# A change to a kernel

A Trainium2 kernel in Tile for eight cores. Each change is traced through the code before it is run; then its result is given, and at the end why.

## The inputs

From the reference program:

~~~python
kernel_name = 'mk_flamingo_gated_d1_seqx_r4_7d5304'
~~~

The reference program's inputs, by name, type and shape, before any split over the cores:

~~~text
x: bfloat16 [16, 128, 256]
ctx_1024: bfloat16 [16, 128, 256]
g_xattn: bfloat16 [1]
g_ffn: bfloat16 [1]
L0_xattn_Wq: bfloat16 [256, 256]
L0_xattn_Wk: bfloat16 [256, 256]
L0_xattn_Wv: bfloat16 [256, 256]
L0_xattn_Wo: bfloat16 [256, 256]
L0_xattn_bo: bfloat16 [256]
L0_ffn_controller: bfloat16 [256, 32, 4]
L0_ffn_f1: bfloat16 [256, 32, 4, 32]
L0_ffn_bias: bfloat16 [32, 4, 32]
L0_ffn_f2: bfloat16 [32, 4, 32, 256]
~~~

## The kernel

This version passes the check below.

~~~python
from contextlib import ExitStack
import ml_dtypes
import numpy as np
from concourse import bass, mybir
from concourse.libnrt import get_dma_mask_from_physical, logical_to_physical_core_id
BF = mybir.dt.bfloat16
F32 = mybir.dt.float32
ALU = mybir.AluOpType
ACTF = mybir.ActivationFunctionType
AX = mybir.AxisListType
NEG = -1e30
def input_shard_spec():
    a = ("core_a", "core_b", "hbm")
    return {"x": (a, None, None), "ctx_1024": (a, None, None)}
def _consts():
    p = np.arange(128)
    q = np.arange(128)
    c2 = {}
    es_of = (p // 32) * 8 + (p % 32) % 8
    rep = np.zeros((128, 4, 128))
    for s in range(4):
        rep[s * 32 + es_of, s, p] = 1.0
    c2["rep"] = rep.reshape(128, 512)
    c2["gx"] = (((p % 32) // 8)[:, None] == (q // 32)[None, :]).astype(np.float32)
    t3 = np.zeros((128, 32), np.float32)
    rest = np.linspace(0.0, 1e-6, 32, dtype=np.float32)
    for k in range(3):
        part = rest.astype(ml_dtypes.bfloat16).astype(np.float32)
        t3[k] = part
        rest = rest - part
    c2["tie"] = t3
    return c2
def _pack(c):
    offs, o = {}, 0
    for k in c:
        offs[k] = (o, o + c[k].shape[1])
        o += c[k].shape[1]
    return np.concatenate(list(c.values()), axis=1).astype(np.float32).astype(ml_dtypes.bfloat16), offs, o
def kernel(tc, ins, outs):
    nc = tc.nc
    out = outs[0]
    c2 = _consts()
    a2, o2, n2 = _pack(c2)
    d2 = nc.inline_tensor(a2, name="cst2")
    with ExitStack() as es:
        sb = es.enter_context(tc.sbuf_pool(name="sb", bufs=1))
        wk = es.enter_context(tc.sbuf_pool(name="wk", bufs=2))
        ps = es.enter_context(tc.psum_pool(name="ps", bufs=2))
        es.enter_context(tc.manual_schedule())
        banks = {k: [f"{k}0", f"{k}1"] for k in "ABCm"}
        def pt(tag, shape, dt=F32):
            t = banks[tag].pop(0)
            banks[tag].append(t)
            return ps.tile(shape, dt, name=f"p{t}", tag=t, bufs=1)
        x_sb = sb.tile([128, 2, 256], BF, name="x_sb")
        ctx_sb = sb.tile([128, 2, 256], BF, name="ctx_sb")
        wn = {k: sb.tile([128, 2, 256], BF, name=f"{k}_n") for k in ("Wq", "Wk")}
        wT = {k: sb.tile([128, 2, 256], BF, name=f"{k}_T") for k in ("Wv", "Wo")}
        cs2 = sb.tile([128, n2], BF, name="cs2")
        ctl = sb.tile([128, 2, 128], BF, name="ctl")
        bnp = sb.tile([128, 128], BF, name="bnp")
        g2 = sb.tile([128, 2], BF, name="g2")
        bop = sb.tile([128, 256], BF, name="bop")
        f1 = sb.tile([128, 2, 4096], BF, name="f1_sb")
        f2 = sb.tile([128, 32, 256], BF, name="f2_sb")
        dma = nc.sync.dma_start
        warm = sb.tile([128, 512], BF, name="warm")
        nc.vector.memset(warm[:], 0.0)
        nc.vector.memset(bnp[:], 0.0)
        nc.vector.memset(bop[:], 0.0)
        def wload(k):
            dma(out=wn[k][:], in_=ins[f"L0_xattn_{k}"][:, :].rearrange("(a p) d -> p a d", p=128))
        nc.scalar.preload_act_table_set("natural_log_exp_and_others")
        dma(out=x_sb[:, 0, :], in_=ins["x"][0, :, :])
        wload("Wk")
        dma(out=x_sb[:, 1, :], in_=ins["x"][1, :, :])
        dma(out=ctx_sb[:], in_=ins["ctx_1024"][:, :, :].rearrange("b t d -> t b d"))
        wload("Wq")
        for k in ("Wv", "Wo"):
            nc.sync.dma_start_transpose(out=wT[k][:], in_=ins[f"L0_xattn_{k}"][:, :])
        dma(out=g2[:, 0:1], in_=ins["g_xattn"][:].unsqueeze(0).to_broadcast([128, 1]))
        dma(out=g2[:, 1:2], in_=ins["g_ffn"][:].unsqueeze(0).to_broadcast([128, 1]))
        dma(out=bnp[0:32, :], in_=ins["L0_ffn_bias"][:, :, :].rearrange("e s f -> (e s f)").rearrange("(b p) -> b p", p=128))
        dma(out=bop[0:1, :], in_=ins["L0_xattn_bo"][:].unsqueeze(0))
        dma(out=cs2[:], in_=d2[:, :])
        dma(out=ctl[:], in_=ins["L0_ffn_controller"][:, :, :].rearrange("(a p) e s -> p a (e s)", p=128))
        f1r = ins["L0_ffn_f1"][:, :, :, :].rearrange("(a p) e s f -> p a (e s f)", p=128)
        f2r = ins["L0_ffn_f2"][:, :, :, :].rearrange("e s f d -> (e s f) d").rearrange("(b p) d -> p b d", p=128)
        for h in range(4):
            dma(out=f1[:, :, 1024 * h : 1024 * h + 1024], in_=f1r[:, :, 1024 * h : 1024 * h + 1024])
        for a, z in ((0, 8), (8, 14), (14, 20), (20, 26), (26, 32)):
            dma(out=f2[:, a:z, :], in_=f2r[:, a:z, :])
        def C(k):
            a, b = o2[k]
            return cs2[:, a:b]
        W4 = {}
        for k in ("Wk", "Wq"):
            W4[k] = sb.tile([128, 2, 16, 32], BF, name=f"{k}_4")
            nc.vector.memset(W4[k][:, :, :, 16:32], 0.0)
        epst = sb.tile([128, 1], F32, name="epst")
        nc.gpsimd.memset(epst[:], 1e-5)
        ones = sb.tile([128, 128], BF, name="ones")
        nc.gpsimd.memset(ones[:], 1.0)
        ident_t = sb.tile([128, 128], BF, name="ident")
        nc.gpsimd.affine_select(
            out=ident_t[:], in_=ones[:], pattern=[[-1, 128]], compare_op=ALU.is_equal, fill=0.0, base=0, channel_multiplier=1
        )
        ident = ident_t[:]
        mqk = sb.tile([128, 128], BF, name="mqk")
        nc.gpsimd.affine_select(
            out=mqk[:], in_=warm[:, 0:128], pattern=[[-1, 128]], compare_op=ALU.is_ge, fill=NEG, base=0, channel_multiplier=1
        )
        mkq = sb.tile([128, 128], BF, name="mkq")
        nc.gpsimd.affine_select(
            out=mkq[:], in_=warm[:, 0:128], pattern=[[1, 128]], compare_op=ALU.is_ge, fill=NEG, base=0, channel_multiplier=-1
        )
        nmx, ibd, pmX = [], [], []
        for n in ("nmx0", "nmx1"):
            t = sb.tile([128, 4, 128], BF, name=n)
            nc.gpsimd.memset(t[:], 0.0)
            nmx.append(t)
        vaug = sb.tile([128, 2, 16, 17], BF, name="vaug")
        nc.gpsimd.memset(vaug[:, :, :, 16:17], 1.0)
        every = [sb.tile([128, 8, 256], BF, name=f"every{b}") for b in range(2)]
        onesrow = sb.tile([128, 1], F32, name="onesrow")
        nc.vector.tensor_reduce(out=onesrow[:], in_=ident_t[:, 16::32], axis=AX.X, op=ALU.max)
        def ln_stats(src):
            st = wk.tile([128, 6], F32, name="st")
            nc.vector.bn_stats(out=st[:], in_=src)
            mv = wk.tile([128, 2], F32, name="mv")
            nc.vector.bn_aggr(out=mv[:], in_=st[:])
            return mv
        def ln_rstd(mv):
            ve = wk.tile([128, 1], F32, name="ve")
            nc.scalar.activation(out=ve[:], in_=mv[:, 1:2], func=ACTF.Ln, bias=epst[:])
            rs = wk.tile([128, 1], F32, name="rs")
            nc.scalar.activation(out=rs[:], in_=ve[:], func=ACTF.Exp, scale=-0.5)
            return mv, rs
        def ln_norm(src, dst, mv, rs):
            nc.vector.tensor_scalar(
                out=dst, in0=src, scalar1=mv[:, 0:1], scalar2=rs[:], op0=ALU.subtract, op1=ALU.mult
            )
        T = {}
        causal = {"S": mqk, "ST": mkq}
        def fill(tag, n, cols=512):
            w = pt(tag, [128, 512])
            for _ in range(n):
                nc.tensor.matmul(out=w[:, 0:cols], lhsT=warm[:, 0:128], rhs=warm[:, 0:cols], start=True, stop=True, skip_group_check=True)
        def masks(key, b, slots, tag):
            for i in slots:
                T[key, b, i] = pt(tag, [128, 4, 128])
                nc.tensor.matmul(
                    out=T[key, b, i][:],
                    lhsT=ident,
                    rhs=causal[key][:].unsqueeze(1).to_broadcast([128, 4, 128]),
                    start=True,
                    stop=False,
                    skip_group_check=True,
                )
        xln = sb.tile([128, 2, 256], BF, name="xln")
        kT = [sb.tile([128, 4, 128], BF, name=f"kT{b}") for b in range(2)]
        qT = [sb.tile([128, 4, 128], BF, name=f"qT{b}") for b in range(2)]
        xT = [sb.tile([128, 2, 128], BF, name=f"xT{b}") for b in range(2)]
        ctxT = [sb.tile([128, 2, 128], BF, name=f"ctxT{b}") for b in range(2)]
        copy = {"act": nc.scalar.copy, "dve": nc.vector.tensor_copy}
        def scaled(eng, o, i, g):
            if eng == "act":
                nc.scalar.activation(out=o, in_=i, func=ACTF.Identity, scale=g)
            else:
                nc.vector.tensor_scalar(out=o, in0=i, scalar1=g, scalar2=None, op0=ALU.mult)
        def wtrans(k, tag):
            for ch in range(2):
                tp = pt(tag, [128, 256], BF)
                for et in range(2):
                    nc.tensor.transpose(
                        out=tp[:, et * 128 : et * 128 + 128], in_=wn[k][:, et, ch * 128 : ch * 128 + 128], identity=ident
                    )
                copy["dve" if ch else "act"](out=W4[k][:, ch, :, 0:16], in_=tp[:].rearrange("p (g r) -> p g r", r=16))
        def trans(dst, src, tag, eng):
            tp = pt(tag, [128, 2, 128], BF)
            for ch in range(2):
                nc.tensor.transpose(out=tp[:, ch, :], in_=src[:, ch * 128 : ch * 128 + 128], identity=ident)
            copy[eng](out=dst[:], in_=tp[:])
        def proj(k, src, vs, tag):
            p = pt(tag, [128, len(vs), 128])
            for n, v in enumerate(vs):
                for ch in range(2):
                    nc.tensor.matmul(
                        out=p[:, n, :],
                        lhsT=W4[k][:, ch, 4 * v : 4 * v + 4, :].rearrange("p g r -> p (g r)"),
                        rhs=src[:, ch, :],
                        start=ch == 0,
                        stop=ch == 1,
                        skip_group_check=True,
                    )
            return p
        def kproj(b, vs, tag, eng):
            p = proj("Wk", ctxT[b], vs, tag)
            o = kT[b][:, vs[0] : vs[-1] + 1, :]
            if eng == "act":
                nc.scalar.activation(out=o, in_=p[:], func=ACTF.Identity, bias=onesrow[:])
            else:
                nc.vector.tensor_scalar(out=o, in0=p[:], scalar1=onesrow[:], scalar2=None, op0=ALU.add)
        def qproj(b, vs, tag, eng):
            p = proj("Wq", xT[b], vs, tag)
            copy[eng](out=qT[b][:, vs[0] : vs[-1] + 1, :], in_=p[:])
        def vproj(b):
            p = pt("m", [128, 256])
            for ch in range(2):
                nc.tensor.matmul(out=p[:], lhsT=ctxT[b][:, ch, :], rhs=wT["Wv"][:, ch, :], start=ch == 0, stop=ch == 1)
            nc.scalar.copy(out=vaug[:, b, :, 0:16], in_=p[:].rearrange("p (h d) -> p h d", h=16))
        def scores(b, slots, vs=(0, 1, 2, 3)):
            for v in vs:
                for i in slots:
                    r = slice(32 * i, 32 * i + 17)
                    nc.tensor.matmul(
                        out=T["S", b, i][:, v, :], lhsT=qT[b][r, v, :], rhs=kT[b][r, v, :], start=False, stop=True, skip_group_check=True
                    )
        def rowmax(b, i):
            nc.vector.tensor_reduce(out=nmx[b][:, :, 32 * i + 16], in_=T["S", b, i][:], axis=AX.X, op=ALU.max, negate=True)
        qT2 = [sb.tile([128, 4, 128], BF, name=f"qTm{b}") for b in range(2)]
        def addmax0(b):
            T["am", b] = pt("m", [128, 4, 128])
            nc.tensor.matmul(out=T["am", b][:], lhsT=ident, rhs=qT[b][:], start=True, stop=False, skip_group_check=True)
        def addmax(b, eng):
            p = T["am", b]
            for v in range(4):
                nc.tensor.matmul(out=p[:, v, :], lhsT=nmx[b][:, v, :], rhs=ident, start=False, stop=True, skip_group_check=True)
            copy[eng](out=qT2[b][:], in_=p[:])
        def scoresT(b, slots, bare=None):
            for i in slots:
                if ("ST", b, i) not in T:
                    T["ST", b, i] = pt(bare, [128, 4, 128])
                    T["bare", b, i] = True
            for v in range(4):
                for i in slots:
                    r = slice(32 * i, 32 * i + 17)
                    nc.tensor.matmul(
                        out=T["ST", b, i][:, v, :], lhsT=kT[b][r, v, :], rhs=qT2[b][r, v, :], start=("bare", b, i) in T, stop=True, skip_group_check=True
                    )
        def expo(b, i):
            pT = wk.tile([128, 4, 128], BF, name="pT", bufs=8)
            nc.scalar.activation(out=pT[:], in_=T["ST", b, i][:], func=ACTF.Exp, scale=0.25)
            if ("bare", b, i) in T:
                pm = wk.tile([128, 4, 128], BF, name="pm", bufs=4)
                nc.gpsimd.affine_select(
                    out=pm[:], in_=pT[:], pattern=[[0, 4], [1, 128]], compare_op=ALU.is_ge, fill=0.0, base=0, channel_multiplier=-1
                )
                pT = pm
            T["p", b, i] = pT
        def pv(b, slots):
            if ("po", b) not in T:
                T["po", b] = pt("m", [128, 16, 17])
            for i in slots:
                for v in range(4):
                    h = 4 * v + i
                    nc.tensor.matmul(
                        out=T["po", b][:, h, :], lhsT=T["p", b, i][:, v, :], rhs=vaug[:, b, h, :], start=True, stop=True, skip_group_check=True
                    )
        def o_rec(b):
            T["rec", b] = wk.tile([128, 16], F32, name="rec")
            nc.vector.reciprocal(out=T["rec", b][:], in_=T["po", b][:, :, 16])
        def o_norm(b):
            po, rec = T["po", b], T["rec", b]
            on = wk.tile([128, 16, 16], BF, name="on")
            nc.vector.tensor_tensor(
                out=on[:], in0=po[:, :, 0:16], in1=rec[:].unsqueeze(2).to_broadcast([128, 16, 16]), op=ALU.mult
            )
            T["on", b] = on[:].rearrange("p h d -> p (h d)")
        def o_trans(b, eng):
            tp = pt("C", [128, 2, 128], BF)
            for ch in range(2):
                nc.tensor.transpose(out=tp[:, ch, :], in_=T["on", b][:, ch * 128 : ch * 128 + 128], identity=ident)
            oT = wk.tile([128, 2, 128], BF, name="oT")
            scaled(eng, oT[:], tp[:], tg[:, 0:1])
            T["oT", b] = oT
        def o_bias():
            X = ps.tile([128, 2, 256], F32, name="pX", tag=banks["m"].pop(0), bufs=1)
            nc.tensor.matmul(out=X[:], lhsT=ident, rhs=x_sb[:], start=True, stop=False, skip_group_check=True)
            nc.tensor.matmul(
                out=X[:], lhsT=ones[:], rhs=bop2[:].unsqueeze(1).to_broadcast([128, 2, 256]), start=False, stop=False, skip_group_check=True
            )
            for b in range(2):
                T["x1", b] = X[:, b, :]
        def o_proj(b):
            for ch in range(2):
                nc.tensor.matmul(
                    out=T["x1", b], lhsT=T["oT", b][:, ch, :], rhs=wT["Wo"][:, ch, :], start=False, stop=ch == 1, skip_group_check=True
                )
        ob = sb.tile([128, 2, 256], BF, name="ob")
        dT = sb.tile([128, 2, 2, 2, 4, 64], BF, name="dT")
        def f_stats(b):
            T["mv", b] = ln_stats(T["x1", b])
        def f_rstd(b):
            T["mv", b] = ln_rstd(T["mv", b])
        def f_norm(b):
            xl = wk.tile([128, 256], BF, name="xl")
            ln_norm(T["x1", b], xl[:], *T["mv", b])
            T["xl", b] = xl
        def f_xlT(b):
            tp = pt("A", [128, 2, 128], BF)
            for ch in range(2):
                nc.tensor.transpose(out=tp[:, ch, :], in_=T["xl", b][:, ch * 128 : ch * 128 + 128], identity=ident)
            xlT = wk.tile([128, 2, 128], BF, name="xlT")
            nc.scalar.copy(out=xlT[:], in_=tp[:])
            T["xlT", b] = xlT
        def f_tie(b):
            pl = pt("m", [128, 4, 32])
            nc.tensor.matmul(
                out=pl[:], lhsT=ones[:], rhs=C("tie").unsqueeze(1).to_broadcast([128, 4, 32]), start=True, stop=False, skip_group_check=True
            )
            T["pl", b] = pl
        def f_logits(b):
            for ch in range(2):
                nc.tensor.matmul(
                    out=T["pl", b][:], lhsT=ctl[:, ch, :], rhs=T["xlT", b][:, ch, :], start=False, stop=ch == 1, skip_group_check=True
                )
        def f_mx(b):
            T["mx", b] = wk.tile([128, 4], F32, name="mx")
            nc.vector.tensor_reduce(out=T["mx", b][:], in_=T["pl", b][:], axis=AX.X, op=ALU.max)
        def f_eq(b):
            pl, mx = T["pl", b], T["mx", b]
            pm = pmX[b][:].rearrange("p g t -> p (g t)")
            diag = bass.AP(tensor=pm.tensor, offset=pm.offset, ap=[list(pm.ap[0]), [160, 4], [1, 32]])
            nc.vector.tensor_tensor(out=diag, in0=pl[:], in1=mx[:].unsqueeze(2).to_broadcast([128, 4, 32]), op=ALU.is_equal)
            T["diag", b] = diag
        def f_perm(b):
            pbd = wk.tile([128, 4, 128], BF, name="pbd")
            tp = pt("A", [128, 4, 128], BF)
            for g in range(4):
                nc.tensor.transpose(out=tp[:, g, :], in_=pmX[b][:, g, :], identity=ident)
            nc.vector.tensor_copy(out=pbd[:], in_=tp[:])
            T["pbd", b] = pbd
        def f_dispatch(b, hf):
            for ch in range(2):
                if b == 0 or hf == 0:
                    T["pd", ch, hf] = pt("AB"[ch], [128, 2, 4, 64])
                else:
                    T["pd", ch, hf] = T["pd", ch, 0]
                nc.tensor.matmul(
                    out=T["pd", ch, hf][:, hf, :, :],
                    lhsT=T["xl", b][:, ch * 128 : ch * 128 + 128],
                    rhs=T["pbd", b][:, :, hf * 64 : hf * 64 + 64],
                    start=True,
                    stop=True,
                    skip_group_check=True,
                )
        def f_dT(b, hf):
            for ch in range(2):
                copy["act" if ch == 0 else "dve"](out=dT[:, hf, ch, b, :, :], in_=T["pd", ch, hf][:, hf, :, :])
        def f_rep(b):
            px = pt("m", [128, 4, 128])
            rep = C("rep").rearrange("p (s r) -> p s r", s=4)
            for s in range(4):
                nc.tensor.matmul(out=px[:, s, :], lhsT=rep[:, s, :], rhs=T["diag", b], start=True, stop=True, skip_group_check=True)
            T["px", b] = px
        def f_pc(b):
            T["pc", b] = pc = wk.tile([128, 4, 128], BF, name="pc")
            nc.scalar.copy(out=pc[:], in_=T["px", b][:])
        def f_pX(b):
            pc = T["pc", b]
            pX = wk.tile([128, 4, 128], BF, name="pX")
            nc.gpsimd.tensor_tensor(out=pX[:], in0=pc[:], in1=gxt[:].unsqueeze(1).to_broadcast([128, 4, 128]), op=ALU.mult)
            T["pX", b] = pX
        def f_bias():
            for hf in range(2):
                T["pi", hf] = pt("C", [128, 2, 16, 16])
                nc.tensor.matmul(
                    out=T["pi", hf][:],
                    lhsT=bnp[:],
                    rhs=BMc[:, 16 * hf : 16 * hf + 16, :].unsqueeze(1).to_broadcast([128, 2, 16, 16]),
                    start=True,
                    stop=False,
                    skip_group_check=True,
                )
        def f_inner(b, hf, kks=range(16)):
            for kk in kks:
                k = 16 * hf + kk
                for ch in range(2):
                    nc.tensor.matmul(
                        out=T["pi", hf][:, b, kk, :].rearrange("p (g e) -> p g e", g=4),
                        lhsT=f1[:, ch, k * 128 : k * 128 + 128],
                        rhs=dT[:, hf, ch, b, :, kk * 4 : kk * 4 + 4],
                        start=False,
                        stop=ch == 1,
                        skip_group_check=True,
                    )
        def f_relu(b, hf):
            t = ibd[b][:, 8 * hf : 8 * hf + 8, :, :]
            piv = T["pi", hf][:, b, :, :].rearrange("p (a two) (g e) -> p a two g e", two=2, g=4)
            for par in range(2):
                o = t[:, :, par, :].rearrange("p a (g e) -> p a g e", g=4)[:, :, :, 4 * par : 4 * par + 4]
                nc.scalar.activation(out=o, in_=piv[:, :, par, :, :], func=ACTF.Relu)
        def f_second(b, sets, engs=("dve", "act", "dve", "act")):
            t = ibd[b]
            if ("it", b) not in T:
                T["it", b] = wk.tile([128, 4, 256], BF, name="it")
            it = T["it", b]
            for s in sets:
                p2 = pt("AB"[s % 2], [128, 256])
                for par in range(2):
                    for j in range(4):
                        a = s * 4 + j
                        nc.tensor.matmul(
                            out=p2[32 * j : 32 * j + 32, :],
                            lhsT=t[:, a, par, :],
                            rhs=f2[:, 2 * a + par, :],
                            start=par == 0,
                            stop=par == 1,
                            skip_group_check=True,
                            tile_position=(0, 32 * j),
                        )
                copy[engs[s]](out=it[:, s, :], in_=p2[:])
        def f_comb(b, sets, last=False):
            for s in sets:
                nc.tensor.matmul(
                    out=T["x1", b],
                    lhsT=T["pX", b][:, s, :],
                    rhs=T["it", b][:, s, :],
                    start=False,
                    stop=last and s == sets[-1],
                    skip_group_check=True,
                )
        def f_out(b):
            copy["act" if b else "dve"](out=ob[:, b, :], in_=T["x1", b])
        outv = out[:, :, :].rearrange("(r b) t d -> b t r d", b=2)
        def send(b, n):
            for arm in tc.SwitchCoreId([mybir.EngineType.Pool, mybir.EngineType.SP], n=512):
                rank = arm.logical % 8
                parity = arm.node_id_4 & 1
                first = arm.logical - rank
                phys = [logical_to_physical_core_id(first + r, parity, trn_type="TRN2") for r in range(8)]
                assert phys[rank] == int(arm) % 128 and {p // 8 for p in phys} == {phys[0] // 8}
                masks_to_0 = [get_dma_mask_from_physical(p, phys[0]) for p in phys]
                if rank == 0:
                    nc.sync.dma_start(out=outv[b][:, 0, :], in_=ob[:, b, :])
                    if b == 0:
                        cc.wait_entry_barrier(synchronizes=[every[0][:], every[1][:]])
                    cc.wait_inc(cc.sems[b], sum(bin(m).count("1") for m in masks_to_0[1:]), acquire=[every[b][:]])
                    cuts = [1 + 7 * k // n for k in range(n + 1)]
                    for r in (slice(*c) for c in zip(cuts, cuts[1:])):
                        nc.sync.dma_start(out=outv[b][:, r, :], in_=every[b][:, r, :])
                else:
                    cc.remote_dma(
                        every[b][:, rank, :],
                        ob[:, b, :],
                        remote_sem=cc.sems[b],
                        pid=phys[0] % 8,
                        routing_id=arm.pa.rid,
                        dma_engine_mask=masks_to_0[rank],
                    )
        al, lo, hi = (0, 1, 2, 3), (0, 1), (2, 3)
        fill("m", 1)
        masks("S", 0, lo, "A")
        masks("S", 0, hi, "B")
        mv0 = ln_rstd(ln_stats(x_sb[:, 0, :]))
        mv1 = ln_stats(x_sb[:, 1, :])
        ln_norm(x_sb[:, 0, :], xln[:, 0, :], *mv0)
        for b in range(2):
            t = sb.tile([128, 4, 128], BF, name=f"pmX{b}")
            nc.gpsimd.memset(t[:], 0.0)
            pmX.append(t)
        for b in range(2):
            t = sb.tile([128, 16, 2, 32], BF, name=f"ibd{b}")
            nc.gpsimd.memset(t[:], 0.0)
            ibd.append(t)
        BMc = sb.tile([128, 32, 16], BF, name="BMc")
        ones4 = ones[:].unsqueeze(2).to_broadcast([128, 128, 16])
        nc.gpsimd.affine_select(
            out=BMc[:], in_=ones4[:, 0:32, :], pattern=[[1, 32], [0, 16]], compare_op=ALU.is_equal, fill=0.0, base=0, channel_multiplier=-1
        )
        zero4 = warm[:].rearrange("p (k g e) -> p k g e", k=32, g=4)
        nc.gpsimd.affine_select(
            out=BMc[32:36, :, :].rearrange("p k (g e) -> p k g e", g=4),
            in_=zero4[32:36],
            pattern=[[0, 32], [0, 4], [1, 4]],
            compare_op=ALU.is_equal,
            fill=NEG,
            base=0,
            channel_multiplier=-1,
        )
        nc.gpsimd.affine_select(
            out=bnp[32:36, :].rearrange("p (e f) -> p e f", e=4),
            in_=ones[32:36, :].rearrange("p (e f) -> p e f", e=4),
            pattern=[[1, 4], [0, 32]],
            compare_op=ALU.is_equal,
            fill=0.0,
            base=0,
            channel_multiplier=-1,
        )
        wtrans("Wk", "C")
        mv1 = ln_rstd(mv1)
        trans(ctxT[0], ctx_sb[:, 0, :], "m", "dve")
        trans(xT[0], xln[:, 0, :], "m", "dve")
        wtrans("Wq", "C")
        ln_norm(x_sb[:, 1, :], xln[:, 1, :], *mv1)
        kproj(0, lo, "m", "act")
        kproj(0, hi, "m", "dve")
        qproj(0, lo, "C", "act")
        qproj(0, hi, "C", "dve")
        trans(ctxT[1], ctx_sb[:, 1, :], "m", "act")
        trans(xT[1], xln[:, 1, :], "m", "act")
        scores(0, al, lo)
        scores(0, al, hi)
        for i in range(4):
            rowmax(0, i)
        kproj(1, al, "m", "act")
        qproj(1, al, "m", "act")
        masks("S", 1, lo, "C")
        masks("S", 1, hi, "A")
        tg = sb.tile([128, 2], F32, name="tg")
        eg = sb.tile([128, 2], F32, name="eg")
        nc.scalar.activation(out=eg[:], in_=g2[:], func=ACTF.Exp, scale=2.0)
        rg = sb.tile([128, 2], F32, name="rg")
        e1 = sb.tile([128, 2], F32, name="e1")
        one1 = sb.tile([128, 1], F32, name="one1")
        nc.gpsimd.memset(one1[:], 1.0)
        nc.scalar.activation(out=e1[:], in_=eg[:], func=ACTF.Ln, bias=one1[:])
        nc.scalar.activation(out=rg[:], in_=e1[:], func=ACTF.Exp, scale=-1.0)
        nc.gpsimd.tensor_scalar(out=tg[:], in0=rg[:], scalar1=-2.0, scalar2=1.0, op0=ALU.mult, op1=ALU.add)
        gxt = sb.tile([128, 128], BF, name="gxt")
        nc.gpsimd.tensor_scalar(out=gxt[:], in0=C("gx"), scalar1=tg[:, 1:2], scalar2=None, op0=ALU.mult)
        bop2 = sb.tile([128, 256], BF, name="bop2")
        nc.gpsimd.tensor_scalar(out=bop2[:], in0=bop[:], scalar1=tg[:, 0:1], scalar2=None, op0=ALU.mult)
        vproj(0)
        scores(1, al)
        addmax0(0)
        addmax(0, "act")
        vproj(1)
        for i in range(4):
            rowmax(1, i)
        masks("ST", 0, (2,), "C")
        scoresT(0, lo, "B")
        masks("ST", 0, (3,), "C")
        scoresT(0, hi)
        addmax0(1)
        for i in range(4):
            expo(0, i)
        addmax(1, "dve")
        masks("ST", 1, hi, "A")
        fill("B", 1, 256)
        pv(0, lo)
        pv(0, hi)
        o_rec(0)
        o_norm(0)
        scoresT(1, lo, "B")
        scoresT(1, hi)
        for i in range(4):
            expo(1, i)
        o_bias()
        o_trans(0, "dve")
        fill("C", 2, 256)
        o_proj(0)
        cc = es.enter_context(tc.collective(replica_groups=[list(range(8))], shared_outs=[e[:] for e in every], sems=2))
        fill("C", 2, 256)
        pv(1, hi)
        pv(1, lo)
        f_stats(0)
        f_rstd(0)
        o_rec(1)
        f_norm(0)
        o_norm(1)
        fill("B", 7, 256)
        f_xlT(0)
        o_trans(1, "act")
        f_tie(0)
        fill("B", 2, 256)
        f_logits(0)
        f_mx(0)
        f_eq(0)
        o_proj(1)
        f_bias()
        f_stats(1)
        f_perm(0)
        f_rstd(1)
        f_rep(0)
        f_pc(0)
        f_norm(1)
        f_dispatch(0, 0)
        f_dispatch(0, 1)
        f_dT(0, 0)
        f_dT(0, 1)
        f_xlT(1)
        f_pX(0)
        f_inner(0, 0, range(8))
        f_tie(1)
        f_logits(1)
        f_mx(1)
        f_eq(1)
        f_inner(0, 0, range(8, 16))
        f_relu(0, 0)
        f_inner(0, 1, range(8))
        f_perm(1)
        f_inner(0, 1, range(8, 16))
        f_relu(0, 1)
        f_rep(1)
        f_dispatch(1, 0)
        f_dispatch(1, 1)
        f_dT(1, 0)
        f_dT(1, 1)
        f_pc(1)
        f_pX(1)
        f_second(0, al)
        f_inner(1, 0)
        f_relu(1, 0)
        f_comb(0, al, last=True)
        f_out(0)
        send(0, 4)
        f_inner(1, 1)
        f_relu(1, 1)
        f_second(1, al)
        f_comb(1, al, last=True)
        f_out(1)
        send(1, 1)
~~~

## The check

Each version is built for the chip and then run in the instruction-level simulator with its race detector on. The run must end, and the outputs must be finite and agree with the reference within bounds. A version can fail by a data race, a semaphore race, a deadlock, NaN or inf, wrong values, a read of memory that it has not written, or a refusal by the build. The simulator fills memory that was never written with NaN and refuses most reads of bytes that still belong to an earlier tile. Tile gives a tile its slot at its first write; tiles of one tag take their slots in the order in which the code first writes them, while other ready work may be reordered; a deadlock over slots is found when the kernel is built. The race detector takes semaphore waits and drains, with what follows from them, as order. Queue order serves between TensorE's matmuls and transposes, except in the row-tile case below; on another engine it does not order a compute instruction's write after an earlier compute instruction's read, whatever the distance. It also counts as data races, when nothing orders them, two engines on one PSUM bank and 32-partition quadrant, reads included; two matmuls from different row tiles of one tiling mode into one bank and quadrant; and two Pool instructions in which different Q7 cores both read or both write the same 16 partitions, the cores being counted from each operand's start partition. A wait on an engine's compute instruction covers its earlier compute instructions. Most reads of SBUF or PSUM bytes last written under another tensor's name are refused, padding included.

## Change 1, to the kernel above

~~~diff
--- before.py
+++ after.py
@@ -114,7 +114,7 @@
         nc.gpsimd.affine_select(
             out=mkq[:], in_=warm[:, 0:128], pattern=[[1, 128]], compare_op=ALU.is_ge, fill=NEG, base=0, channel_multiplier=-1
         )
-        nmx, ibd, pmX = [], [], []
+        nmx, ibd = [], []
         for n in ("nmx0", "nmx1"):
             t = sb.tile([128, 4, 128], BF, name=n)
             nc.gpsimd.memset(t[:], 0.0)
@@ -288,7 +288,7 @@
                     out=T["x1", b], lhsT=T["oT", b][:, ch, :], rhs=wT["Wo"][:, ch, :], start=False, stop=ch == 1, skip_group_check=True
                 )
         ob = sb.tile([128, 2, 256], BF, name="ob")
-        dT = sb.tile([128, 2, 2, 2, 4, 64], BF, name="dT")
+        dT = sb.tile([128, 2, 4, 2, 128], BF, name="dT")
         def f_stats(b):
             T["mv", b] = ln_stats(T["x1", b])
         def f_rstd(b):
@@ -320,34 +320,37 @@
             nc.vector.tensor_reduce(out=T["mx", b][:], in_=T["pl", b][:], axis=AX.X, op=ALU.max)
         def f_eq(b):
             pl, mx = T["pl", b], T["mx", b]
-            pm = pmX[b][:].rearrange("p g t -> p (g t)")
-            diag = bass.AP(tensor=pm.tensor, offset=pm.offset, ap=[list(pm.ap[0]), [160, 4], [1, 32]])
-            nc.vector.tensor_tensor(out=diag, in0=pl[:], in1=mx[:].unsqueeze(2).to_broadcast([128, 4, 32]), op=ALU.is_equal)
-            T["diag", b] = diag
+            eq = wk.tile([128, 4, 32], BF, name="eq")
+            nc.vector.tensor_tensor(out=eq[:], in0=pl[:], in1=mx[:].unsqueeze(2).to_broadcast([128, 4, 32]), op=ALU.is_equal)
+            T["diag", b] = eq[:]
         def f_perm(b):
-            pbd = wk.tile([128, 4, 128], BF, name="pbd")
-            tp = pt("A", [128, 4, 128], BF)
-            for g in range(4):
-                nc.tensor.transpose(out=tp[:, g, :], in_=pmX[b][:, g, :], identity=ident)
+            pbd = wk.tile([128, 128], BF, name="pbd")
+            tp = pt("A", [128, 128], BF)
+            nc.tensor.transpose(out=tp[:], in_=T["diag", b].rearrange("p g t -> p (g t)"), identity=ident)
             nc.vector.tensor_copy(out=pbd[:], in_=tp[:])
             T["pbd", b] = pbd
-        def f_dispatch(b, hf):
-            for ch in range(2):
-                if b == 0 or hf == 0:
-                    T["pd", ch, hf] = pt("AB"[ch], [128, 2, 4, 64])
-                else:
-                    T["pd", ch, hf] = T["pd", ch, 0]
-                nc.tensor.matmul(
-                    out=T["pd", ch, hf][:, hf, :, :],
-                    lhsT=T["xl", b][:, ch * 128 : ch * 128 + 128],
-                    rhs=T["pbd", b][:, :, hf * 64 : hf * 64 + 64],
-                    start=True,
-                    stop=True,
-                    skip_group_check=True,
-                )
-        def f_dT(b, hf):
-            for ch in range(2):
-                copy["act" if ch == 0 else "dve"](out=dT[:, hf, ch, b, :, :], in_=T["pd", ch, hf][:, hf, :, :])
+        def f_dispatch(b, gs):
+            if b == 0:
+                for g in gs:
+                    T["pd", b, g] = pt("AB"[g % 2], [128, 2, 128])[:]
+            elif 0 in gs:
+                two = [pt(t, [128, 2, 2, 128]) for t in "AB"]
+                for g in range(4):
+                    T["pd", b, g] = two[g % 2][:, g // 2, :, :]
+            for ch in range(2):
+                for g in gs:
+                    r = slice(32 * g, 32 * g + 32)
+                    nc.tensor.matmul(
+                        out=T["pd", b, g][:, ch, :],
+                        lhsT=T["xl", b][r, ch * 128 : ch * 128 + 128],
+                        rhs=T["pbd", b][r, :],
+                        start=True,
+                        stop=True,
+                        skip_group_check=True,
+                    )
+        def f_dT(b, es):
+            for g in range(4):
+                copy["act" if g % 2 == 0 else "dve"](out=dT[:, b, g, :, es[0] : es[1]], in_=T["pd", b, g][:, :, es[0] : es[1]])
         def f_rep(b):
             px = pt("m", [128, 4, 128])
             rep = C("rep").rearrange("p (s r) -> p s r", s=4)
@@ -380,7 +383,7 @@
                     nc.tensor.matmul(
                         out=T["pi", hf][:, b, kk, :].rearrange("p (g e) -> p g e", g=4),
                         lhsT=f1[:, ch, k * 128 : k * 128 + 128],
-                        rhs=dT[:, hf, ch, b, :, kk * 4 : kk * 4 + 4],
+                        rhs=dT[:, b, :, ch, k * 4 : k * 4 + 4],
                         start=False,
                         stop=ch == 1,
                         skip_group_check=True,
@@ -456,10 +459,6 @@
         mv0 = ln_rstd(ln_stats(x_sb[:, 0, :]))
         mv1 = ln_stats(x_sb[:, 1, :])
         ln_norm(x_sb[:, 0, :], xln[:, 0, :], *mv0)
-        for b in range(2):
-            t = sb.tile([128, 4, 128], BF, name=f"pmX{b}")
-            nc.gpsimd.memset(t[:], 0.0)
-            pmX.append(t)
         for b in range(2):
             t = sb.tile([128, 16, 2, 32], BF, name=f"ibd{b}")
             nc.gpsimd.memset(t[:], 0.0)
@@ -576,10 +575,9 @@
         f_rep(0)
         f_pc(0)
         f_norm(1)
-        f_dispatch(0, 0)
-        f_dispatch(0, 1)
-        f_dT(0, 0)
-        f_dT(0, 1)
+        f_dispatch(0, al)
+        f_dT(0, (0, 64))
+        f_dT(0, (64, 128))
         f_xlT(1)
         f_pX(0)
         f_inner(0, 0, range(8))
@@ -593,11 +591,10 @@
         f_perm(1)
         f_inner(0, 1, range(8, 16))
         f_relu(0, 1)
+        f_dispatch(1, lo)
         f_rep(1)
-        f_dispatch(1, 0)
-        f_dispatch(1, 1)
-        f_dT(1, 0)
-        f_dT(1, 1)
+        f_dispatch(1, hi)
+        f_dT(1, (0, 128))
         f_pc(1)
         f_pX(1)
         f_second(0, al)
~~~

### Trace

1. The hunks, in the diff's order.
   - `nmx, ibd = [], []` drops the `pmX` list.
   - `dT` goes from `[128,2,2,2,4,64]` to `[128,2,4,2,128]`, now (b, g, ch, es).
   - `f_eq` writes a `wk` tile `eq` `[128,4,32]` instead of a diagonal inside `pmX`.
   - `f_perm` does one transpose into an "A" tile `[128,128]`, with `pbd` now `[128,128]`.
   - `f_dispatch(b, gs)` uses 32-row matmuls. For b=0 there are four PSUM tiles on tags A and B, and for b=1 two tiles.
   - `f_dT(b, es)` copies per g.
   - `f_inner` reads `dT[:, b, :, ch, k*4:k*4+4]`.
   - The two Pool memsets of `pmX` go.
   - The calls for b=0 are regrouped. For b=1 the order is `f_dispatch(1, lo)`, `f_rep(1)`, `f_dispatch(1, hi)`, `f_dT(1,(0,128))`.

2. Does any line still read `pmX`? The old users by name were `f_eq`, `f_perm` and the setup loop, and all three are rewritten or gone; `f_rep` read it only through `T["diag", b]`, which is now `eq`. The parameter `es` of `f_dT` shadows the ExitStack only inside that function, so `es.enter_context(tc.collective(...))` is unaffected.

3. Do the removed memsets carry an order that other Pool work needs? The neighbours are the `ibd` memsets, the full `BMc` select and then the `BMc[32:36]` select. The last two overlap in what they write, with different cores on partitions 32 to 35, so Tile orders that pair by their own dependency. A wait on the full `BMc` select covers the earlier Pool reads of `warm` and `ones`. The second wait needed is for `bnp[32:36]`, which reads `ones[32:36]` on core 0 against the full `BMc` select's read on core 2. It follows the `BMc[32:36]` instruction, which came after that wait. None of this passes through `pmX`.

4. Are the values the same? `pl` is (es, g, t) with 32 tokens per group. The old diagonal put `eq[es,g,t]` at column 160g+t, which is block g, token 32g+t. Each transpose therefore gave `pbd[tok, g, es]`, zero outside group g. The new transpose of `"p g t -> p (g t)"` gives `pbd[32g+t, es]`. Contracting rows 32g to 32g+31 of `xl` with the same rows of `pbd` drops only zeros. For g=3, r is 96:128, and both operands start at 96.

5. Does `f_inner` find its data? For k=0 it reads es 0:4; for k=15, es 60:64; for k=31, es 124:128. The old address was hf*64+4kk, and with k=16hf+kk that is 4k. The slice shape is `[128,4,4]`, (g, e), matching the output's `g=4` view. For b=0, `f_dT(0,(0,64))` and `f_dT(0,(64,128))` write every g, both ch and all 128 columns before `f_inner(0,…)`. For b=1 a single call covers 0:128. No NaN bytes remain.

6. New operands. `eq` is written by VectorE from one PSUM input and one SBUF input, into SBUF. The transpose writes 128 bf16 elements per partition at unit step, so every pair fills a word. The b=0 `pd` tile holds 2·128·4 = 1024 bytes; the b=1 tile holds 2·2·128·4 = 2048 bytes, exactly one bank. Each matmul output is 128 columns. All are legal. `wk` shrinks, since `pbd` loses 768 bytes per buffer while `eq` adds 256 per buffer. The `pmX` tiles disappear.

7. Can the tags deadlock? The A sequence before was `f_xlT(0)`, `f_perm(0)`, two dispatch tiles, `f_xlT(1)`, `f_perm(1)`, one dispatch tile. It is the same now. B takes two tiles for b=0 and one for b=1, also as before. The b=0 tiles' readers, in `f_dT(0,…)`, are issued before `f_xlT(1)` asks for A. For b=1, g=0 and g=1 make the first writes of both tiles. `f_rep(1)` takes "m", whose count is unchanged. No cycle appears.

8. Which banks do row tiles share for b=0? g=0 and g=2 take the two A tags, g=1 and g=3 the two B tags. That is four banks, one row tile each, and ch=0 and ch=1 stay in the same row tile. The B banks last held `fill` matmuls with no reader; those are K=128, followed by 32-row matmuls. `masks` then `scores` uses the same sequence of full array then row tile in one bank, and MATMULs start and complete in program order as the Trainium skill's TensorE page states.

9. For b=1, g=0 and g=2 share the A bank, and g=1 and g=3 share the B bank. Does row tile 2 write while row tile 0 is still writing, on all four quadrants (M=128)? The Trainium skill's PSUM page says that pair collides if simultaneous, and queue order is not enough across row tiles. Between them stand the four matmuls of `f_rep(1)`: `lhsT=rep[:, s, :]`, `rhs=T["diag", b]`, K=128, M=128. They use every row group, so they are not another row tile of the same tiling mode. Row tile 0 precedes the full-array matmul by queue order, and the full-array matmul precedes row tile 2 likewise. Under `manual_schedule` the program order keeps `f_rep` between `lo` and `hi`. Within `lo`, g=0 and g=1 are in different banks; within `hi`, g=2 and g=3 are too. Whether the detector takes the chain through a full-array matmul as order is the one point not printed outright; the stated rule for TensorE supports it.

10. Does `start=True` by a later g harm an earlier one? It clears has_written bits over the bank, not data. Every `pd` output is a single matmul with `start=True, stop=True`, so nothing accumulates and the earlier columns stay.

11. Do readers collide? In `f_dT`, even g goes to ScalarE and reads only A banks, while odd g goes to VectorE and reads only B banks. For b=1 both halves of the A tile are read by ScalarE alone, after `hi`. Tile makes the copies wait on the matmuls, and `f_dT(1,…)` is issued after all eight.

12. Weighing: values, coverage, slots and legality all close. The riskiest new access is g=2 into the bank that g=0 wrote, closed by the full-array `f_rep(1)` placed between `f_dispatch(1, lo)` and `f_dispatch(1, hi)`. If that chain were not counted, the outcome would be a data race. The forecast is a pass.

Verdict before the run: it passes the check (chance of passing: 75 in 100).

### Result

The version failed with a data race.

~~~text
concourse.bass_interp.WorkerRaceCondition: Worker process crashed during simulation: 1 (exit code 1), 2 (exit code 1), 3 (exit code 1), 4 (exit code 1), 5 (exit code 1), 6 (exit code 1), 7 (exit code 1), 8 (exit code 1)
Worker 1 raised bass_rust.PsumBankConflict: PSUM bank conflict (core 0): PE WRITE(pA0_688) and the earlier PE WRITE(pA0_688) both use PSUM bank 1, partitions 0-31, and nothing orders them: the earlier instruction is PE instruction #576 and engine PE is only synchronized with PE instructions through #538. PSUM collision: two Tensor Engine matmuls from different row tiles (stationary operands at SBUF partitions 0 and 64, tiling mode 32x128) write the same PSUM bank quadrant (partitions 0-127 and 0-127) without ordering. The PE array runs different row tiles of one tiling mode concurrently; on tr [cut]
Prior Instruction I-692 :  PE Matmult out=[dt.float32@pA0_688_set+128:[[512, 128], [1, 128]]] in=[dt.bfloat16@pbd_666_set:[[128, 32], [1, 128]], dt.bfloat16@xl_579_set+128:[[256, 32], [1, 128]]] start_tensor_calc=True stop_tensor_calc=True tile_size=(32, 128) tile_position=(0, 0) ldweights=False  layer=timed_kernel
Current Instruction I-699 :  PE Matmult out=[dt.float32@pA0_688_set+256:[[512, 128], [1, 128]]] in=[dt.bfloat16@pbd_666_set+8192:[[128, 32], [1, 128]], dt.bfloat16@xl_579_set+16384:[[256, 32], [1, 128]]] start_tensor_calc=True stop_tensor_calc=True tile_size=(32, 128) tile_position=(64, 0) ldweights=False  layer=timed_kernel
Prior Instruction Traceback:
File "kernel.py", line 594, in kernel
f_dispatch(1, lo)
File "kernel.py", line 343, in f_dispatch
nc.tensor.matmul(
~~~

## Trying a fix

The message sets PE instruction #576, I-692, against I-699, both writing `pA0_688` in bank 1; it is cut after "on tr". Offset +128 is g=0, ch=1 of the b=1 tile `[128, 2, 2, 128]`, row tile 0; +256 is g=2, ch=0, row tile 64. `two[g % 2][:, g // 2, :, :]` puts both in one bank. The four `f_rep(1)` matmuls between them give only queue order, which does not serve across row tiles: PE is synchronized only through #538. Step 9 wrongly took that chain as order. The same line pairs g=1 with g=3 in the B tile. A repair can give every row tile its own bank, or put a real wait or an explicit drain between; four tiles, as for b=0, supply the former for both pairs without splitting the copies.

~~~diff
--- before.py
+++ after.py
@@ -331,11 +331,6 @@
             T["pbd", b] = pbd
         def f_dispatch(b, gs):
-            if b == 0:
-                for g in gs:
-                    T["pd", b, g] = pt("AB"[g % 2], [128, 2, 128])[:]
-            elif 0 in gs:
-                two = [pt(t, [128, 2, 2, 128]) for t in "AB"]
-                for g in range(4):
-                    T["pd", b, g] = two[g % 2][:, g // 2, :, :]
+            for g in gs:
+                T["pd", b, g] = pt("AB"[g % 2], [128, 2, 128])[:]
             for ch in range(2):
                 for g in gs:
~~~

For b=1, g=0 and g=2 now take the two A banks, g=1 and g=3 the two B banks, so each bank holds one row tile. The new risk is slots: the second A tile needs the `f_perm(1)` tile free, but its copy into `pbd` already precedes the dispatch. The B tiles wait for the `f_dT(0, ...)` copies, and `f_second(0, al)` for those of `f_dT(1, ...)`, all issued earlier. No cycle appears, and a hidden second fault is the main remaining doubt. Chance of passing: 91 in 100.

The patched version passed the check.

The run confirms that one bank per row tile removes the reported conflict of g=0 with g=2, and it reports none for g=1 with g=3; the patched version was not run on a chip. The patch cures the fault by separate banks, not by a wait between the row tiles. It gives up the two-tile packing of b=1: the first two tiles of `f_second(0, al)` now reuse banks of g=0 and g=1, so they wait for those copies.

## Why change 1 failed

The deciding rule is the check's: queue order serves between TensorE instructions, except across row tiles. A full-array matmul queued between two row tiles is still only queue order and did not count; a wait covering the earlier write, or an explicit drain, orders such a pair, and separate banks avoid it. Before the change `f_dispatch` contracted all 128 rows, so its two halves in one bank were never different row tiles. The Trainium skill's PSUM page gives simultaneous writes from different row tiles to one bank and quadrant as a real collision on trn2; whether the two would meet on a chip with `f_rep(1)` between them, the runs do not show.

The trace in hindsight. Step 9 found the exact pair and then closed it wrongly. It said "Row tile 0 precedes the full-array matmul by queue order, and the full-array matmul precedes row tile 2 likewise", and that "the stated rule for TensorE supports it". The rule's exception carries no exemption for a full-array matmul in between. Chaining two queue orders was an assumption about the detector, which step 9 half admitted. Step 12 repeats the error when it calls the access "closed by the full-array `f_rep(1)`", though it names the right outcome if that chain is not counted.

Step 8 leaned on MATMULs completing in program order, which serves the pairs it named, a full-array matmul followed by one row tile. Its conclusion for b=0 stands, since each g there has its own bank. The same layout was open for b=1: step 7's count of A and B tiles leaves room for two more, because the earlier tiles of both tags have readers issued before `f_dispatch(1, lo)`.

To carry over. When a full-height matmul is split into row tiles, check that no two row tiles of one tiling mode write one PSUM bank and quadrant unless a semaphore wait or drain, or what follows from one, orders them; full-array matmuls queued in between did not count as order for this check.
